# A change to a kernel

A Trainium2 kernel in Tile for eight cores. Each change is traced through the code before it is run; then its result is given, and at the end why.

## The inputs

From the reference program:

~~~python
kernel_name = 'mk_cond_resid_d2_seqx_r4_6558fc'
~~~

The reference program's inputs, by name, type and shape, before any split over the cores:

~~~text
x: bfloat16 [2, 1024, 256]
cond_256: bfloat16 [2, 64]
L0_cond_q_right: bfloat16 [4, 64]
L0_cond_spectral_gate: bfloat16 [1, 1, 1, 64]
L1_cond_Wq: bfloat16 [256, 256]
L1_cond_Wk: bfloat16 [256, 256]
L1_cond_Wv: bfloat16 [256, 256]
L1_cond_Wo: bfloat16 [256, 256]
L1_cond_g1w: bfloat16 [256, 64]
L1_cond_g1b: bfloat16 [256]
L1_cond_b1w: bfloat16 [256, 64]
L1_cond_b1b: bfloat16 [256]
L1_cond_g2w: bfloat16 [256, 64]
L1_cond_g2b: bfloat16 [256]
L1_cond_b2w: bfloat16 [256, 64]
L1_cond_b2b: bfloat16 [256]
L1_cond_gate_w: bfloat16 [1024, 256]
L1_cond_hid_w: bfloat16 [1024, 256]
L1_cond_out_w: bfloat16 [256, 1024]
~~~

## The kernel

This version passes the check below.

~~~python
import ml_dtypes
import numpy as np
from contextlib import ExitStack
import concourse.bass as bass
from concourse import mybir
from concourse.libnrt import PhysicalAddress
from concourse.replica_groups import get_dma_mask_from_physical, logical_to_physical_core_id
BF = mybir.dt.bfloat16
F32 = mybir.dt.float32
I32 = mybir.dt.int32
ACT = mybir.ActivationFunctionType
OP = mybir.AluOpType
AX = mybir.AxisListType
ET = mybir.EngineType
D_LO, D_HI = 1e-20, 1e30
def input_shard_spec():
    own = ("core_b", "hbm")
    return {
        "x": ("core_a", own, None),
        "L1_cond_gate_w": (own, None),
        "L1_cond_hid_w": (own, None),
        "L1_cond_out_w": (None, own),
    }
C_ID, C_DG, C_EYE, C_MSK, C_SEL = 0, 128, 192, 200, 208
N_SEL = 32
C_END = C_SEL + 2 * N_SEL
def _const_table():
    ls = np.array([[0, -1, -1, -1], [1, 0, -1, 1], [1, 1, 0, -1], [1, -1, 1, 0]], np.float32)
    rx = np.zeros((4, 4, 4), np.float32)
    rx[0] = np.eye(4)
    rx[1] = [[0, -1, 0, 0], [1, 0, 0, 0], [0, 0, 0, 1], [0, 0, -1, 0]]
    rx[2] = [[0, 0, -1, 0], [0, 0, 0, -1], [1, 0, 0, 0], [0, 1, 0, 0]]
    rx[3] = [[0, 0, 0, -1], [0, 0, 1, 0], [0, -1, 0, 0], [1, 0, 0, 0]]
    rx[1:] *= -1.0
    tab = np.zeros((128, C_END), np.float32)
    tab[:, C_ID:C_ID + 128] = np.eye(128)
    eye = np.eye(4)
    for p in range(128):
        jj = p // 64
        tab[p, C_DG + p % 64] = 1.0
        for i in range(4):
            for jt in range(2):
                tab[p, C_EYE + i * 2 + jt] = eye[i, 2 * jt + jj]
        tab[p, C_MSK + p // 16] = 0.25
    for jj in range(2):
        s = tab[:, C_SEL + jj * N_SEL:]
        s[0, 0:16] = eye.reshape(16)
        s[1, 0:16] = ls.reshape(16)
        for i in range(4):
            for jt in range(2):
                s[2 + i, 16 + jt * 4:20 + jt * 4] = rx[i].T[2 * jt + jj]
        s[0, 24] = s[1, 25] = 1.0
        for i in range(4):
            s[2 + i, 28 + i] = 1.0
    return tab
def kernel(tc, ins, outs):
    nc = tc.nc
    x = ins["x"].rearrange("b t d -> (b t) d")
    out = outs[0].rearrange("b t d -> (b t) d")
    W = lambda n: ins["L1_cond_" + n]
    table = nc.inline_tensor(_const_table().astype(ml_dtypes.bfloat16), name="const_table")
    pe, a, v, g, sp = nc.tensor, nc.scalar, nc.vector, nc.gpsimd, nc.sync
    with ExitStack() as es:
        cp = es.enter_context(tc.tile_pool(name="cp", bufs=1))
        wk = es.enter_context(tc.tile_pool(name="wk", bufs=2))
        pp = es.enter_context(tc.tile_pool(name="pp", bufs=4))
        ps = es.enter_context(tc.tile_pool(name="ps", bufs=2, space=bass.MemoryType.PSUM))
        po = es.enter_context(tc.tile_pool(name="po", bufs=1, space=bass.MemoryType.PSUM))
        pm = es.enter_context(tc.tile_pool(name="pm", bufs=2, space=bass.MemoryType.PSUM))
        ct = lambda shape, dt, name: cp.tile(shape, dt, name=name)
        wt_ = lambda shape, dt, name: wk.tile(shape, dt, tag=name, name=name)
        def pmt(name="pmt"):
            return pm.tile([128, 512], F32, tag="m", name=name)
        def pst(name="S"):
            return ps.tile([128, 1024], F32, tag="S", name=name)
        land = ct([128, 8, 2, 256], BF, "land")
        KR = ct([128, 3, 512], BF, "KR")
        VR = ct([128, 3, 544], BF, "VR")
        FR = ct([128, 3, 1536], BF, "FR")
        cc = es.enter_context(tc.collective(replica_groups=[list(range(8))],
                                            shared_outs=[land[:], KR[:], VR[:], FR[:]], sems=3))
        kvsem, fsem, recv = cc.sems
        main = tc.manual_schedule(engines={ET.PE, ET.Activation, ET.DVE, ET.Pool, ET.SP})
        main.__enter__()
        qn = ct([6, 64], BF, "qn")
        gt = ct([1, 64], BF, "gt")
        tab = ct([128, C_END], BF, "tab")
        xs = ct([128, 2, 256], BF, "xs")
        gw = ct([128, 4, 2, 64], BF, "gw")
        gb = ct([128, 4, 2], BF, "gb")
        tb = ct([128, 64], BF, "tb")
        wn = {n: ct([128, 2, 256], BF, n) for n in ["Wq", "Wk", "Wv", "Wo", "gate_w", "hid_w", "out_w"]}
        qp = lambda n: W(n).rearrange("(q p) d -> p q d", p=128)
        qb = lambda n: W(n).rearrange("(q p) -> p q", p=128)
        sp.dma_start(out=tab[:], in_=table[:, :])
        a.dma_start(out=qn[0:2], in_=ins["cond_256"][:, :])
        sp.dma_start(out=qn[2:6], in_=ins["L0_cond_q_right"][:, :])
        a.dma_start(out=gt[:], in_=ins["L0_cond_spectral_gate"].rearrange("a b c d -> (a b c) d"))
        sp.dma_start(out=xs[:], in_=x.rearrange("(q p) d -> p q d", p=128))
        for i, n in enumerate(["g1", "b1"]):
            g.dma_start(out=gw[:, i], in_=qp(n + "w"))
        a.dma_start(out=wn["Wq"][:], in_=qp("Wq"))
        a.dma_start(out=wn["Wk"][:], in_=qp("Wk"))
        a.dma_start(out=wn["Wv"][:], in_=qp("Wv"))
        bat = sp.snap(sp.partition_id() // 4)
        sp.dma_start(out=tb[:], in_=ins["cond_256"][bass.ds(bat, 1), :].partition_broadcast(128))
        for i, n in enumerate(["g1", "b1"]):
            sp.dma_start(out=gb[:, i], in_=qb(n + "b"))
        a.preload_act_table_set("exp_and_others")
        for n in ["gate_w", "hid_w", "out_w", "Wo"]:
            sp.dma_start(out=wn[n][:], in_=qp(n))
        for i, n in ((2, "g2"), (3, "b2")):
            sp.dma_start(out=gw[:, i], in_=qp(n + "w"))
            sp.dma_start(out=gb[:, i], in_=qb(n + "b"))
        ident = tab[:, C_ID:C_ID + 128]
        jk = ct([128, 512], BF, "jk")
        ones = ct([128, 1], BF, "ones")
        VA = ct([128, 544], BF, "VA")
        VAv = VA[:].rearrange("p (k h d) -> p k h d", k=2, h=16)
        v.memset(jk[:], 0.0)
        v.memset(ones[:], 1.0)
        mhalf = ct([128, 2], F32, "mhalf")
        v.memset(mhalf[:], -0.5)
        v.memset(VAv[:, :, :, 16:17], 1.0)
        def rsqrt(dst, src, eps):
            g.tensor_scalar(src, src, eps, None, OP.add)
            g.tensor_tensor(dst, src, mhalf[:, 0:dst.shape[1]], OP.pow)
        oA = po.tile([128, 512], F32, tag="O0", name="oA")
        oB = po.tile([128, 512], F32, tag="O1", name="oB")
        def warm(k, n=512):
            for _ in range(k):
                pe.matmul(oA[:, 0:n], jk[:, 0:128], jk[:, 0:n], start=True, stop=True)
        warm(6)
        tq = pmt("tq")
        for jj in range(2):
            r = slice(64 * jj, 64 * jj + 64)
            pe.matmul(tq[r, 0:N_SEL], qn[:], tab[0:6, C_SEL + jj * N_SEL:C_SEL + (jj + 1) * N_SEL],
                      start=True, stop=True)
        tg = pmt("tg")
        for jj in range(2):
            r = slice(64 * jj, 64 * jj + 64)
            pe.matmul(tg[r, 0:1], gt[:], ones[0:1, :], start=True, stop=True)
        qs = ct([128, N_SEL], F32, "qs")
        v.tensor_copy(qs[:], tq[:, 0:N_SEL])
        sq = ct([128, 2, 4], F32, "sq")
        q8 = qs[:, 24:32].rearrange("p (a b) -> p a b", a=2)
        v.tensor_mul(sq[:], q8, q8)
        nn = ct([128, 2], F32, "nn")
        prod = ct([128, 4, 2, 4], F32, "prod")
        Lb = qs[:, 0:16].rearrange("p (i o k) -> p i o k", i=4, o=1).broadcast_to([128, 4, 2, 4])
        Rb = qs[:, 16:24].rearrange("p (o j k) -> p o j k", o=1, j=2).broadcast_to([128, 4, 2, 4])
        M8 = ct([128, 8], F32, "M8")
        rn = ct([128, 2], F32, "rn")
        rs = ct([128, 1], F32, "rs")
        v.tensor_tensor(prod[:], Lb, Rb, OP.mult)
        v.tensor_reduce(nn[:], sq[:], AX.X, OP.add)
        rsqrt(rn[:], nn[:], 1e-8)
        v.tensor_reduce(M8[:].rearrange("p (i j) -> p i j", i=4), prod[:], AX.X, OP.add)
        v.tensor_scalar(M8[:], M8[:], tg[:, 0:1], None, OP.mult)
        v.tensor_mul(rs[:], rn[:, 0:1], rn[:, 1:2])
        M = ct([128, 4, 2], BF, "M")
        v.scalar_tensor_tensor(M[:].rearrange("p i j -> p (i j)"), M8[:], rs[:], tab[:, C_EYE:C_EYE + 8],
                               OP.mult, OP.add)
        A = ct([128, 2, 256], BF, "A")
        A2 = ct([128, 2, 256], BF, "A2")
        dg = tab[:, C_DG:C_DG + 64].rearrange("p (o c) -> p o c", o=1).broadcast_to([128, 4, 64])
        for jt in range(2):
            v.tensor_tensor(A[:, jt].rearrange("p (i c) -> p i c", i=4), dg,
                            M[:, :, jt:jt + 1].broadcast_to([128, 4, 64]), OP.mult)
        gains, gprods = [], []
        def gain_products(s):
            gp = ct([128, 4, 64], F32, f"gprod{s}")
            g.tensor_tensor(gp[:], gw[:, 2 * s:2 * s + 2].rearrange("p a q d -> p (a q) d"),
                            tb[:].rearrange("p (o d) -> p o d", o=1).broadcast_to([128, 4, 64]), OP.mult)
            gprods.append(gp)
        def gain_sums(s):
            gs = ct([128, 4], F32, f"gs{s}")
            v.tensor_reduce(gs[:], gprods[s][:], AX.X, OP.add)
            v.tensor_tensor(gs[:], gs[:], gb[:, 2 * s:2 * s + 2].rearrange("p a q -> p (a q)"), OP.add)
            gains.append(gs)
        gain_products(0)
        def transpose4(src, t16):
            for i in range(2):
                for q in range(2):
                    pe.transpose(t16[:, i * 256 + q * 128:i * 256 + q * 128 + 128],
                                 src[:, q, i * 128:(i + 1) * 128], ident)
        flat = lambda t: t.rearrange("p a b -> p (a b)")
        xT = ct([128, 2, 256], BF, "xT")
        wt = {n: ct([128, 2, 256], BF, n + "T") for n in ["Wq", "Wk", "Wv", "Wo"]}
        FW = ct([128, 3, 512], BF, "FW")
        t = pmt("txT")[:].bitcast(BF)
        transpose4(xs, t)
        a.copy(flat(xT[:]), t[:, 0:512])
        tw = pst("tw")
        tq16, tk16 = tw[:, 0:512].bitcast(BF), tw[:, 512:1024].bitcast(BF)
        transpose4(wn["Wq"], tq16)
        transpose4(wn["Wk"], tk16)
        KT = ct([128, 2, 256], BF, "KT")
        Qs = ct([128, 2, 2, 128], BF, "Qs")
        QP = ct([128, 2, 2, 8, 128], BF, "QP")
        xn = ct([128, 2, 256], BF, "xn")
        x1 = pst("x1")
        x1q = [x1[:, q * 512:q * 512 + 256] for q in range(2)]
        tsl = [slice(q * 128, (q + 1) * 128) for q in range(2)]
        for q in range(2):
            for i in range(2):
                pe.matmul(x1q[q], xT[:, i, tsl[q]], A[:, i, :], start=i == 0, stop=i == 1)
        tv16 = pmt("tv")[:].bitcast(BF)
        transpose4(wn["Wv"], tv16)
        inv1, z1 = [], []
        for q in range(2):
            junk = wt_([128, 256], BF, "junk")
            ss = wt_([128, 1], F32, "ss")
            a.activation(junk[:], x1q[q], ACT.Square, scale=1.0 / 16, accum_out=ss[:])
            inv = wt_([128, 1], F32, "inv")
            rsqrt(inv[:], ss[:], 1e-6)
            inv1.append(inv)
        v.tensor_copy(flat(wt["Wq"][:]), tq16[:, 0:512])
        v.tensor_copy(flat(wt["Wk"][:]), tk16[:, 0:512])
        a.copy(flat(wt["Wv"][:]), tv16[:, 0:512])
        for q in range(2):
            z = wt_([128, 256], BF, "z")
            v.tensor_scalar(z[:], x1q[q], inv1[q][:], None, OP.mult)
            z1.append(z)
            if q == 0:
                gain_sums(0)
        qk = [oA, oB]
        def own_norm(q):
            t16 = pmt()[:].bitcast(BF)
            for i in range(2):
                pe.transpose(t16[:, i * 128:(i + 1) * 128], z1[q][:, i * 128:(i + 1) * 128], ident)
            for i in range(2):
                v.tensor_scalar(xn[:, i, tsl[q]], t16[:, i * 128:(i + 1) * 128], gains[0][:, i:i + 1],
                                gains[0][:, 2 + i:3 + i], OP.mult, OP.add)
        def own_qk(q):
            for n, o in (("Wq", 0), ("Wk", 256)):
                for c in range(2):
                    for i in range(2):
                        pe.matmul(qk[q][:, o + c * 128:o + (c + 1) * 128], wt[n][:, i, c * 128:(c + 1) * 128],
                                  xn[:, i, tsl[q]], start=i == 0, stop=i == 1)
            a.copy(Qs[:, q], qk[q][:, 0:256].rearrange("p (c l) -> p c l", c=2))
            a.copy(KT[:, :, tsl[q]], qk[q][:, 256:512].rearrange("p (c m) -> p c m", c=2))
        def q_masks(lt, c):
            for h in range(8):
                v.tensor_scalar(QP[:, lt, c, h], Qs[:, lt, c], tab[:, C_MSK + h:C_MSK + h + 1], None, OP.mult)
        vt = {}
        def own_v(q):
            t = vt[q] = pmt()
            for i in range(2):
                pe.matmul(t[:, 0:256], xn[:, i, tsl[q]], wt["Wv"][:, i], start=i == 0, stop=i == 1)
        def own_v_out(q):
            v.tensor_copy(VAv[:, q, :, 0:16], vt[q][:, 0:256].rearrange("p (h d) -> p h d", h=16))
        def keys(slot, c, kt):
            if slot == 0:
                return KT[:, c, kt * 128:(kt + 1) * 128]
            return KR[:, slot - 1, c * 256 + kt * 128:c * 256 + kt * 128 + 128]
        def vals(slot, kt, h):
            if slot == 0:
                return VAv[:, kt, h, :]
            return VR[:, slot - 1, kt * 272 + h * 17:kt * 272 + h * 17 + 17]
        def fw(n, s):
            j = ("gate_w", "hid_w", "out_w").index(n)
            return (FW[:, j] if s == 0 else FR[:, s - 1, j * 512:(j + 1) * 512]).rearrange("p (i m) -> p i m", i=2)
        tiles = [(0, kt, lt, c) for lt in range(2) for c in range(2) for kt in range(2)]
        tiles += [(s, kt, lt, c) for lt in range(2) for s in range(1, 4) for kt in range(2) for c in range(2)]
        n = len(tiles)
        last = {lt: max(i for i, t in enumerate(tiles) if t[2] == lt) for lt in range(2)}
        first = {lt: min(i for i, t in enumerate(tiles) if t[2] == lt) for lt in range(2)}
        St, Pt, O = {}, {}, {}
        def scores(i):
            s, kt, lt, c = tiles[i]
            S = St[i] = pst()
            for hf in range(2):
                pe.matmul(S[:, hf * 512:(hf + 1) * 512], keys(s, c, kt),
                          QP[:, lt, c, hf * 4:hf * 4 + 4].rearrange("p h l -> p (h l)"), start=True, stop=True)
        def probs(i):
            P = Pt[i] = pp.tile([128, 1024], BF, tag="P", name="P")
            a.activation(P[:], St.pop(i)[:], ACT.Exp)
        def weighted(i):
            s, kt, lt, c = tiles[i]
            P = Pt.pop(i)
            if lt not in O:
                O[lt] = po.tile([128, 512], F32, tag=f"O{lt}", name=f"O{lt}")
            for hh in range(8):
                h = c * 8 + hh
                pe.matmul(O[lt][:, h * 17:(h + 1) * 17], P[:, hh * 128:(hh + 1) * 128], vals(s, kt, h),
                          start=(i == first[lt] and hh == 0), stop=(i == last[lt] and hh == 7))
        def ffn_weight(j, nm):
            t16 = pmt()[:].bitcast(BF)
            transpose4(wn[nm], t16)
            v.tensor_copy(FW[:, j], t16[:, 0:512])
        def wo_weight():
            t16 = pmt()[:].bitcast(BF)
            transpose4(wn["Wo"], t16)
            v.tensor_copy(flat(wt["Wo"][:]), t16[:, 0:512])
        def arms(engines):
            for arm in tc.SwitchCoreId(engines, n=512):
                r = arm.logical % 8
                yield arm, r, lambda d: logical_to_physical_core_id(
                    (arm.logical - r + d) % 128, arm.node_id_4, trn_type="TRN2")
        def send_to_batch(pairs, sem):
            for arm, r, phys in arms([ET.Pool]):
                for s in range(1, 4):
                    dst = phys(r // 4 * 4 + (r + s) % 4)
                    pa = PhysicalAddress.from_phys(dst, node_id=arm.node_id_4)
                    mask = get_dma_mask_from_physical(arm.pa.phys, dst)
                    for src, land_ in pairs:
                        cc.remote_dma(land_[:, 3 - s], src, remote_sem=sem, pid=pa.pnc, routing_id=pa.rid,
                                      dma_engine_mask=mask)
        OT = ct([128, 2, 256], BF, "OT")
        xn2 = ct([128, 2, 256], BF, "xn2")
        act = ct([128, 8, 256], BF, "act")
        res = ct([128, 2, 256], BF, "res")
        okt = ct([128, 2, 16], BF, "okt")
        class Tail:
            def __init__(self, lt, late, silu, hpool=True):
                self.lt, self.late, self.silu, self.hpool = lt, late, silu, hpool
                self.ls = slice(lt * 128, (lt + 1) * 128)
                self.hv = {}
            def Ov(self, c):
                return O[self.lt][:, c * 136:(c + 1) * 136].rearrange("p (h d) -> p h d", h=8)
            def norm(self, c):
                Ov = self.Ov(c)
                rec = wt_([128, 8, 1], F32, "rec")
                v.reciprocal(rec[:], Ov[:, :, 16:17])
                On = self.On = wt_([128, 128], BF, "On")
                v.tensor_tensor(On[:].rearrange("p (h d) -> p h d", h=8), Ov[:, :, 0:16],
                                rec[:].broadcast_to([128, 8, 16]), OP.mult)
            def check(self, c):
                Ov = self.Ov(c)
                ok = wt_([128, 8, 1], F32, "ok")
                v.tensor_scalar(ok[:], Ov[:, :, 16:17], D_LO, None, OP.is_ge)
                v.scalar_tensor_tensor(okt[:, self.lt, c * 8:c * 8 + 8].rearrange("p (h o) -> p h o", o=1),
                                       Ov[:, :, 16:17], D_HI, ok[:], OP.is_le, OP.mult)
            def tr(self, c):
                t16 = pmt()[:].bitcast(BF)
                pe.transpose(t16[:, 0:128], self.On[:], ident)
                v.tensor_copy(OT[:, c, self.ls], t16[:, 0:128])
            def h0(self):
                self.h = po.tile([128, 512], F32, tag="O0", name="h") if self.late and self.hpool else pmt()
                for i in range(2):
                    pe.matmul(self.h[:, 0:256], xT[:, i, self.ls], A[:, i], start=i == 0, stop=False)
            def h1(self, i):
                pe.matmul(self.h[:, 0:256], OT[:, i, self.ls], wt["Wo"][:, i], start=False, stop=i == 1)
            def rms(self):
                junk = wt_([128, 256], BF, "junk")
                ss = wt_([128, 1], F32, "ss")
                self.inv = wt_([128, 1], F32, "inv")
                a.activation(junk[:], self.h[:, 0:256], ACT.Square, scale=1.0 / 16, accum_out=ss[:])
                rsqrt(self.inv[:], ss[:], 1e-6)
                self.hb = wt_([128, 256], BF, "hb")
                v.tensor_copy(self.hb[:], self.h[:, 0:256])
            def diag(self):
                self.dg = wt_([128, 128], BF, "dgi")
                v.tensor_scalar(self.dg[:], ident, self.inv[:], None, OP.mult)
            def xn(self):
                t = pmt()
                for i in range(2):
                    pe.matmul(t[:, i * 128:(i + 1) * 128], self.hb[:, i * 128:(i + 1) * 128], self.dg[:],
                              start=True, stop=True)
                for i in range(2):
                    v.tensor_scalar(xn2[:, i, self.ls], t[:, i * 128:(i + 1) * 128], gains[1][:, i:i + 1],
                                    gains[1][:, 2 + i:3 + i], OP.mult, OP.add)
            def proj(self, nm, hf):
                if self.late:
                    if nm == "gate_w":
                        self.GH = pst("GH")
                    t = self.GH[:, 0:512] if nm == "gate_w" else self.GH[:, 512:1024]
                else:
                    t = pmt()[:]
                self.hv[nm, hf] = t
                for k in range(4):
                    w = fw(nm, hf * 2 + k // 2)
                    for i in range(2):
                        pe.matmul(t[:, k * 128:(k + 1) * 128], w[:, i, (k % 2) * 128:(k % 2) * 128 + 128],
                                  xn2[:, i, self.ls], start=i == 0, stop=i == 1)
            def nonlin(self, hf):
                e = self.e = wt_([128, 512], F32, "e")
                if self.silu:
                    a.activation(e[:], self.hv["gate_w", hf], ACT.Silu)
                else:
                    a.activation(e[:], self.hv["gate_w", hf], ACT.Tanh, scale=0.5)
            def gate(self, hf):
                k4 = lambda t: t.rearrange("p (k l) -> p k l", k=4)
                dst = act[:, hf * 4:hf * 4 + 4, self.ls]
                if self.silu:
                    v.tensor_tensor(dst, k4(self.e[:]), k4(self.hv["hid_w", hf]), OP.mult)
                    return
                s = wt_([128, 512], F32, "sil")
                v.scalar_tensor_tensor(s[:], self.e[:], 1.0, self.hv["gate_w", hf], OP.add, OP.mult)
                v.scalar_tensor_tensor(act[:, hf * 4:hf * 4 + 4, self.ls], k4(s[:]), 0.5, k4(self.hv["hid_w", hf]),
                                       OP.mult, OP.mult)
            def y0(self):
                self.y = pmt()
                for i in range(2):
                    pe.matmul(self.y[:, 0:256], xT[:, i, self.ls], A2[:, i], start=i == 0, stop=False)
                    pe.matmul(self.y[:, 0:256], OT[:, i, self.ls], wt["Wo"][:, i], start=False, stop=False)
            def y1(self, hf):
                for k in range(hf * 4, hf * 4 + 4):
                    pe.matmul(self.y[:, 0:256], act[:, k, self.ls], fw("out_w", k // 2)[:, k % 2],
                              start=False, stop=k == 7)
            def out(self):
                v.tensor_copy(res[:, self.lt], self.y[:, 0:256])
            def ffn(self):
                self.proj("gate_w", 0)
                self.nonlin(0)
                self.proj("hid_w", 0)
                self.gate(0)
                self.proj("gate_w", 1)
                self.nonlin(1)
                self.proj("hid_w", 1)
                self.gate(1)
                self.y0()
                self.y1(0)
                self.y1(1)
                self.out()
        TA, TB = Tail(0, False, False), Tail(1, True, True)
        slots = {i: [] for i in range(n)}
        def at(i, *fs):
            slots[i] += fs
        at(1, lambda: q_masks(1, 0))
        at(3, lambda: q_masks(1, 1))
        at(4, lambda: ffn_weight(0, "gate_w"))
        at(5, lambda: ffn_weight(1, "hid_w"))
        at(6, lambda: ffn_weight(2, "out_w"))
        at(7, wo_weight, lambda: gain_sums(1))
        b = last[0]
        at(b, lambda: TA.norm(0))
        at(b + 1, lambda: TA.tr(0), lambda: TA.norm(1), lambda: TA.check(0))
        at(b + 2, lambda: TA.tr(1), TA.h0, lambda: TA.h1(0), lambda: TA.check(1))
        at(b + 3, lambda: TA.h1(1))
        at(b + 4, TA.rms)
        at(b + 5, TA.diag)
        at(b + 6, TA.xn)
        at(b + 7, lambda: TA.proj("gate_w", 0))
        at(b + 8, lambda: TA.proj("hid_w", 0), lambda: TA.nonlin(0))
        at(b + 9, lambda: TA.gate(0), lambda: TA.proj("gate_w", 1))
        at(b + 10, lambda: TA.proj("hid_w", 1), lambda: TA.nonlin(1))
        at(b + 11, lambda: TA.gate(1), TA.y0, lambda: TA.y1(0))
        at(n - 2, TB.h0)
        own_norm(0)
        own_qk(0)
        own_norm(1)
        own_qk(1)
        q_masks(0, 0)
        scores(0)
        scores(1)
        own_v(0)
        own_v(1)
        q_masks(0, 1)
        own_v_out(0)
        own_v_out(1)
        for i in range(n):
            probs(i)
            if i + 2 < n:
                scores(i + 2)
            weighted(i)
            for f in slots[i]:
                f()
            if i == 0:
                send_to_batch(((KT[:].rearrange("p c m -> p (c m)"), KR), (VA[:], VR)), kvsem)
                cc.wait_inc(kvsem, 6 * 16, acquire=[KR[:], VR[:]])
                g.tensor_scalar(A2[:], A[:], 2.0, None, OP.mult)
                gain_products(1)
            if i == 8:
                send_to_batch(((FW[:].rearrange("p j m -> p (j m)"), FR),), fsem)
                cc.wait_inc(fsem, 3 * 16, acquire=[FR[:]])
        a.preload_act_table_set("silu_and_others")
        TB.norm(0)
        TB.tr(0)
        TB.norm(1)
        TB.tr(1)
        TB.h1(0)
        TB.h1(1)
        TB.rms()
        TA.y1(1)
        TA.out()
        TB.check(0)
        TB.check(1)
        TB.diag()
        TB.xn()
        fl = pmt()
        pe.matmul(fl[0:1, 0:32], ones[:], okt[:].rearrange("p a h -> p (a h)"), start=True, stop=True)
        cnt = ct([1, 1], F32, "cnt")
        cnti = ct([1, 1], I32, "cnti")
        v.tensor_reduce(cnt[:], fl[0:1, 0:32], AX.X, OP.add)
        v.tensor_copy(cnti[:], cnt[:])
        TB.ffn()
        main.__exit__(None, None, None)
        good = nc.values_load(cnti[0:1, 0:1], min_val=0, max_val=4096)
        with tc.If(good < 4096):
            for lt in range(2):
                O[lt] = po.tile([128, 512], F32, tag=f"O{lt}", name=f"Of{lt}")
                for h in range(16):
                    c, hh = h // 8, h % 8
                    S = pst()
                    for s in range(4):
                        mv = KT[:, c, :] if s == 0 else KR[:, s - 1, c * 256:c * 256 + 256]
                        pe.matmul(S[:, s * 256:(s + 1) * 256], QP[:, lt, c, hh], mv, start=True, stop=True)
                    mx = wt_([128, 1], F32, "mx")
                    v.tensor_reduce(mx[:], S[:], AX.X, OP.max)
                    v.tensor_scalar(mx[:], mx[:], -1.0, None, OP.mult)
                    P = pp.tile([128, 1024], BF, tag="P", name="P")
                    a.activation(P[:], S[:], ACT.Exp, bias=mx[:])
                    t16 = pmt()[:].bitcast(BF)
                    for k in range(8):
                        pe.transpose(t16[:, k * 128:(k + 1) * 128], P[:, k * 128:(k + 1) * 128], ident)
                    PT = pp.tile([128, 1024], BF, tag="P", name="PT")
                    v.tensor_copy(PT[:], t16)
                    for k in range(8):
                        pe.matmul(O[lt][:, h * 17:(h + 1) * 17], PT[:, k * 128:(k + 1) * 128], vals(k // 2, k % 2, h),
                                  start=(h == 0 and k == 0), stop=(h == 15 and k == 7))
                T = Tail(lt, True, True, hpool=False)
                T.norm(0)
                T.tr(0)
                T.norm(1)
                T.tr(1)
                T.h0()
                T.h1(0)
                T.h1(1)
                T.rms()
                T.diag()
                T.xn()
                T.ffn()
        for arm, r, phys in arms([ET.Pool, ET.SP]):
            root = phys(0)
            if r == 0:
                cc.wait_entry_barrier(synchronizes=[land[:]])
                nrecv = sum(get_dma_mask_from_physical(phys(s), root).bit_count() for s in range(1, 8))
                cc.wait_inc(recv, nrecv, acquire=[land[:]])
                sp.dma_start(out=out[0:256, :].rearrange("(q p) d -> p q d", p=128), in_=res[:])
                sp.dma_start(out=out[256:2048, :].rearrange("(r q p) d -> p (r q) d", p=128, q=2),
                             in_=land[:, 1:8].rearrange("p r q d -> p (r q) d"))
            else:
                pa = PhysicalAddress.from_phys(root, node_id=arm.node_id_4)
                mask = get_dma_mask_from_physical(arm.pa.phys, root)
                cc.remote_dma(land[:, r], res[:], remote_sem=recv, pid=pa.pnc, routing_id=pa.rid,
                              dma_engine_mask=mask)
~~~

## The check

Each version is built for the chip and then run in the instruction-level simulator with its race detector on. The run must end, and the outputs must be finite and agree with the reference within bounds. A version can fail by a data race, a semaphore race, a deadlock, NaN or inf, wrong values, a read of memory that it has not written, or a refusal by the build. The simulator fills memory that was never written with NaN and refuses most reads of bytes that still belong to an earlier tile. Tile gives a tile its slot at its first write; tiles of one tag take their slots in the order in which the code first writes them, while other ready work may be reordered; a deadlock over slots is found when the kernel is built.

## Change 1, to the kernel above

~~~diff
--- before.py
+++ after.py
@@ -73,13 +73,16 @@
             return pm.tile([128, 512], F32, tag="m", name=name)
         def pst(name="S"):
             return ps.tile([128, 1024], F32, tag="S", name=name)
-        land = ct([128, 8, 2, 256], BF, "land")
+        landA = ct([128, 8, 256], BF, "landA")
+        landB = ct([128, 8, 258], BF, "landB")
+        landR = ct([128, 8, 256], BF, "landR")
+        v.memset(landB[:, :, 256:257], 1.0)
         KR = ct([128, 3, 512], BF, "KR")
         VR = ct([128, 3, 544], BF, "VR")
         FR = ct([128, 3, 1536], BF, "FR")
         cc = es.enter_context(tc.collective(replica_groups=[list(range(8))],
-                                            shared_outs=[land[:], KR[:], VR[:], FR[:]], sems=3))
-        kvsem, fsem, recv = cc.sems
+                                            shared_outs=[landA[:], landB[:], landR[:], KR[:], VR[:], FR[:]], sems=5))
+        kvsem, fsem, semA, semB, semR = cc.sems
         main = tc.manual_schedule(engines={ET.PE, ET.Activation, ET.DVE, ET.Pool, ET.SP})
         main.__enter__()
         qn = ct([6, 64], BF, "qn")
@@ -119,18 +122,22 @@
         VAv = VA[:].rearrange("p (k h d) -> p k h d", k=2, h=16)
         v.memset(jk[:], 0.0)
         v.memset(ones[:], 1.0)
-        mhalf = ct([128, 2], F32, "mhalf")
+        jones = ct([128, 128], BF, "jones")
+        v.memset(jones[:], 1.0)
+        mhalf = ct([128, 1], F32, "mhalf")
         v.memset(mhalf[:], -0.5)
         v.memset(VAv[:, :, :, 16:17], 1.0)
         def rsqrt(dst, src, eps):
-            g.tensor_scalar(src, src, eps, None, OP.add)
-            g.tensor_tensor(dst, src, mhalf[:, 0:dst.shape[1]], OP.pow)
+            v.tensor_scalar(src, src, eps, None, OP.add)
+            g.tensor_tensor(dst, src, mhalf[:], OP.pow)
         oA = po.tile([128, 512], F32, tag="O0", name="oA")
         oB = po.tile([128, 512], F32, tag="O1", name="oB")
         def warm(k, n=512):
             for _ in range(k):
                 pe.matmul(oA[:, 0:n], jk[:, 0:128], jk[:, 0:n], start=True, stop=True)
         warm(6)
+        mf = ct([128, 8], F32, "mf")
+        g.tensor_copy(mf[:], tab[:, C_MSK:C_MSK + 8])
         tq = pmt("tq")
         for jj in range(2):
             r = slice(64 * jj, 64 * jj + 64)
@@ -152,12 +159,14 @@
         M8 = ct([128, 8], F32, "M8")
         rn = ct([128, 2], F32, "rn")
         rs = ct([128, 1], F32, "rs")
+        pr = ct([128, 1], F32, "pr")
+        v.tensor_reduce(nn[:], sq[:], AX.X, OP.add)
         v.tensor_tensor(prod[:], Lb, Rb, OP.mult)
-        v.tensor_reduce(nn[:], sq[:], AX.X, OP.add)
-        rsqrt(rn[:], nn[:], 1e-8)
+        v.tensor_scalar(rn[:], nn[:], 1e-8, None, OP.add)
         v.tensor_reduce(M8[:].rearrange("p (i j) -> p i j", i=4), prod[:], AX.X, OP.add)
+        v.tensor_mul(pr[:], rn[:, 0:1], rn[:, 1:2])
+        g.tensor_tensor(rs[:], pr[:], mhalf[:], OP.pow)
         v.tensor_scalar(M8[:], M8[:], tg[:, 0:1], None, OP.mult)
-        v.tensor_mul(rs[:], rn[:, 0:1], rn[:, 1:2])
         M = ct([128, 4, 2], BF, "M")
         v.scalar_tensor_tensor(M[:].rearrange("p i j -> p (i j)"), M8[:], rs[:], tab[:, C_EYE:C_EYE + 8],
                                OP.mult, OP.add)
@@ -202,47 +211,58 @@
         x1 = pst("x1")
         x1q = [x1[:, q * 512:q * 512 + 256] for q in range(2)]
         tsl = [slice(q * 128, (q + 1) * 128) for q in range(2)]
+        warm(2, 256)
         for q in range(2):
             for i in range(2):
                 pe.matmul(x1q[q], xT[:, i, tsl[q]], A[:, i, :], start=i == 0, stop=i == 1)
         tv16 = pmt("tv")[:].bitcast(BF)
         transpose4(wn["Wv"], tv16)
-        inv1, z1 = [], []
+        warm(5, 256)
+        ss1 = [wt_([128, 1], F32, "ss") for q in range(2)]
+        inv1 = [wt_([128, 1], F32, "inv") for q in range(2)]
         for q in range(2):
             junk = wt_([128, 256], BF, "junk")
-            ss = wt_([128, 1], F32, "ss")
-            a.activation(junk[:], x1q[q], ACT.Square, scale=1.0 / 16, accum_out=ss[:])
-            inv = wt_([128, 1], F32, "inv")
-            rsqrt(inv[:], ss[:], 1e-6)
-            inv1.append(inv)
+            a.activation(junk[:], x1q[q], ACT.Square, scale=1.0 / 16, accum_out=ss1[q][:])
         v.tensor_copy(flat(wt["Wq"][:]), tq16[:, 0:512])
         v.tensor_copy(flat(wt["Wk"][:]), tk16[:, 0:512])
         a.copy(flat(wt["Wv"][:]), tv16[:, 0:512])
-        for q in range(2):
+        rsqrt(inv1[0][:], ss1[0][:], 1e-6)
+        gain_sums(0)
+        rsqrt(inv1[1][:], ss1[1][:], 1e-6)
+        z1 = []
+        def own_z(q):
             z = wt_([128, 256], BF, "z")
             v.tensor_scalar(z[:], x1q[q], inv1[q][:], None, OP.mult)
             z1.append(z)
-            if q == 0:
-                gain_sums(0)
         qk = [oA, oB]
-        def own_norm(q):
-            t16 = pmt()[:].bitcast(BF)
+        zt = {}
+        def own_zt(q):
+            zt[q] = pmt()[:].bitcast(BF)
             for i in range(2):
-                pe.transpose(t16[:, i * 128:(i + 1) * 128], z1[q][:, i * 128:(i + 1) * 128], ident)
-            for i in range(2):
-                v.tensor_scalar(xn[:, i, tsl[q]], t16[:, i * 128:(i + 1) * 128], gains[0][:, i:i + 1],
-                                gains[0][:, 2 + i:3 + i], OP.mult, OP.add)
-        def own_qk(q):
-            for n, o in (("Wq", 0), ("Wk", 256)):
-                for c in range(2):
-                    for i in range(2):
-                        pe.matmul(qk[q][:, o + c * 128:o + (c + 1) * 128], wt[n][:, i, c * 128:(c + 1) * 128],
-                                  xn[:, i, tsl[q]], start=i == 0, stop=i == 1)
-            a.copy(Qs[:, q], qk[q][:, 0:256].rearrange("p (c l) -> p c l", c=2))
-            a.copy(KT[:, :, tsl[q]], qk[q][:, 256:512].rearrange("p (c m) -> p c m", c=2))
-        def q_masks(lt, c):
-            for h in range(8):
-                v.tensor_scalar(QP[:, lt, c, h], Qs[:, lt, c], tab[:, C_MSK + h:C_MSK + h + 1], None, OP.mult)
+                pe.transpose(zt[q][:, i * 128:(i + 1) * 128], z1[q][:, i * 128:(i + 1) * 128], ident)
+        def own_xn(q, i, eng):
+            src, gi, bi = zt[q][:, i * 128:(i + 1) * 128], gains[0][:, i:i + 1], gains[0][:, 2 + i:3 + i]
+            if eng is a:
+                a.activation(xn[:, i, tsl[q]], src, ACT.Identity, scale=gi, bias=bi)
+            else:
+                v.tensor_scalar(xn[:, i, tsl[q]], src, gi, bi, OP.mult, OP.add)
+        def own_qk(q, nm):
+            o = 0 if nm == "Wq" else 256
+            for c in range(2):
+                for i in range(2):
+                    pe.matmul(qk[q][:, o + c * 128:o + (c + 1) * 128], wt[nm][:, i, c * 128:(c + 1) * 128],
+                              xn[:, i, tsl[q]], start=i == 0, stop=i == 1)
+        def own_q_out(q, eng):
+            (a.copy if eng is a else v.tensor_copy)(Qs[:, q], qk[q][:, 0:256].rearrange("p (c l) -> p c l", c=2))
+        def own_k_out(q, eng):
+            (a.copy if eng is a else v.tensor_copy)(KT[:, :, tsl[q]], qk[q][:, 256:512].rearrange("p (c m) -> p c m", c=2))
+        def q_masks(lt, c, hs, eng):
+            for h in hs:
+                m = tab[:, C_MSK + h:C_MSK + h + 1]
+                if eng is a:
+                    a.activation(QP[:, lt, c, h], Qs[:, lt, c], ACT.Copy, scale=mf[:, h:h + 1])
+                else:
+                    eng.tensor_scalar(QP[:, lt, c, h], Qs[:, lt, c], m, None, OP.mult)
         vt = {}
         def own_v(q):
             t = vt[q] = pmt()
@@ -261,21 +281,25 @@
         def fw(n, s):
             j = ("gate_w", "hid_w", "out_w").index(n)
             return (FW[:, j] if s == 0 else FR[:, s - 1, j * 512:(j + 1) * 512]).rearrange("p (i m) -> p i m", i=2)
-        tiles = [(0, kt, lt, c) for lt in range(2) for c in range(2) for kt in range(2)]
+        tiles = [(0, kt, lt, c) for lt in range(2) for kt in range(2) for c in range(2)]
         tiles += [(s, kt, lt, c) for lt in range(2) for s in range(1, 4) for kt in range(2) for c in range(2)]
         n = len(tiles)
         last = {lt: max(i for i, t in enumerate(tiles) if t[2] == lt) for lt in range(2)}
         first = {lt: min(i for i, t in enumerate(tiles) if t[2] == lt) for lt in range(2)}
         St, Pt, O = {}, {}, {}
-        def scores(i):
+        def scores(i, hfs=(0, 1)):
             s, kt, lt, c = tiles[i]
-            S = St[i] = pst()
-            for hf in range(2):
+            if i not in St:
+                St[i] = pst()
+            S = St[i]
+            for hf in hfs:
                 pe.matmul(S[:, hf * 512:(hf + 1) * 512], keys(s, c, kt),
                           QP[:, lt, c, hf * 4:hf * 4 + 4].rearrange("p h l -> p (h l)"), start=True, stop=True)
         def probs(i):
             P = Pt[i] = pp.tile([128, 1024], BF, tag="P", name="P")
-            a.activation(P[:], St.pop(i)[:], ACT.Exp)
+            S = St.pop(i)
+            for w in ((0, 512), (512, 1024)) if i == 0 else ((0, 1024),):
+                a.activation(P[:, w[0]:w[1]], S[:, w[0]:w[1]], ACT.Exp)
         def weighted(i):
             s, kt, lt, c = tiles[i]
             P = Pt.pop(i)
@@ -310,20 +334,21 @@
         OT = ct([128, 2, 256], BF, "OT")
         xn2 = ct([128, 2, 256], BF, "xn2")
         act = ct([128, 8, 256], BF, "act")
-        res = ct([128, 2, 256], BF, "res")
+        resA = ct([128, 256], BF, "resA")
+        resB = ct([128, 258], BF, "resB")
         okt = ct([128, 2, 16], BF, "okt")
         class Tail:
             def __init__(self, lt, late, silu, hpool=True):
                 self.lt, self.late, self.silu, self.hpool = lt, late, silu, hpool
                 self.ls = slice(lt * 128, (lt + 1) * 128)
-                self.hv = {}
+                self.hv, self.On, self.e = {}, {}, {}
             def Ov(self, c):
                 return O[self.lt][:, c * 136:(c + 1) * 136].rearrange("p (h d) -> p h d", h=8)
             def norm(self, c):
                 Ov = self.Ov(c)
                 rec = wt_([128, 8, 1], F32, "rec")
                 v.reciprocal(rec[:], Ov[:, :, 16:17])
-                On = self.On = wt_([128, 128], BF, "On")
+                On = self.On[c] = wt_([128, 128], BF, "On")
                 v.tensor_tensor(On[:].rearrange("p (h d) -> p h d", h=8), Ov[:, :, 0:16],
                                 rec[:].broadcast_to([128, 8, 16]), OP.mult)
             def check(self, c):
@@ -334,7 +359,7 @@
                                        Ov[:, :, 16:17], D_HI, ok[:], OP.is_le, OP.mult)
             def tr(self, c):
                 t16 = pmt()[:].bitcast(BF)
-                pe.transpose(t16[:, 0:128], self.On[:], ident)
+                pe.transpose(t16[:, 0:128], self.On[c][:], ident)
                 v.tensor_copy(OT[:, c, self.ls], t16[:, 0:128])
             def h0(self):
                 self.h = po.tile([128, 512], F32, tag="O0", name="h") if self.late and self.hpool else pmt()
@@ -346,10 +371,15 @@
                 junk = wt_([128, 256], BF, "junk")
                 ss = wt_([128, 1], F32, "ss")
                 self.inv = wt_([128, 1], F32, "inv")
-                a.activation(junk[:], self.h[:, 0:256], ACT.Square, scale=1.0 / 16, accum_out=ss[:])
+                self.hb = wt_([128, 256], BF, "hb")
+                if self.late:
+                    a.activation(junk[:], self.h[:, 0:256], ACT.Square, scale=1.0 / 16, accum_out=ss[:])
+                    v.tensor_copy(self.hb[:], self.h[:, 0:256])
+                else:
+                    v.tensor_copy(self.hb[:], self.h[:, 0:256])
+                    v.scalar_tensor_tensor(junk[:], self.hb[:], 1.0 / 256, self.hb[:], OP.mult, OP.mult,
+                                           accum_out=ss[:])
                 rsqrt(self.inv[:], ss[:], 1e-6)
-                self.hb = wt_([128, 256], BF, "hb")
-                v.tensor_copy(self.hb[:], self.h[:, 0:256])
             def diag(self):
                 self.dg = wt_([128, 128], BF, "dgi")
                 v.tensor_scalar(self.dg[:], ident, self.inv[:], None, OP.mult)
@@ -359,10 +389,13 @@
                     pe.matmul(t[:, i * 128:(i + 1) * 128], self.hb[:, i * 128:(i + 1) * 128], self.dg[:],
                               start=True, stop=True)
                 for i in range(2):
-                    v.tensor_scalar(xn2[:, i, self.ls], t[:, i * 128:(i + 1) * 128], gains[1][:, i:i + 1],
-                                    gains[1][:, 2 + i:3 + i], OP.mult, OP.add)
+                    src, gi, bi = t[:, i * 128:(i + 1) * 128], gains[1][:, i:i + 1], gains[1][:, 2 + i:3 + i]
+                    if self.late and i == 1:
+                        a.activation(xn2[:, i, self.ls], src, ACT.Identity, scale=gi, bias=bi)
+                    else:
+                        v.tensor_scalar(xn2[:, i, self.ls], src, gi, bi, OP.mult, OP.add)
             def proj(self, nm, hf):
-                if self.late:
+                if self.late or hf == 1:
                     if nm == "gate_w":
                         self.GH = pst("GH")
                     t = self.GH[:, 0:512] if nm == "gate_w" else self.GH[:, 512:1024]
@@ -375,19 +408,19 @@
                         pe.matmul(t[:, k * 128:(k + 1) * 128], w[:, i, (k % 2) * 128:(k % 2) * 128 + 128],
                                   xn2[:, i, self.ls], start=i == 0, stop=i == 1)
             def nonlin(self, hf):
-                e = self.e = wt_([128, 512], F32, "e")
-                if self.silu:
+                e = self.e[hf] = wt_([128, 512], F32, "e")
+                if self.silu or hf == 1:
                     a.activation(e[:], self.hv["gate_w", hf], ACT.Silu)
                 else:
                     a.activation(e[:], self.hv["gate_w", hf], ACT.Tanh, scale=0.5)
             def gate(self, hf):
                 k4 = lambda t: t.rearrange("p (k l) -> p k l", k=4)
                 dst = act[:, hf * 4:hf * 4 + 4, self.ls]
-                if self.silu:
-                    v.tensor_tensor(dst, k4(self.e[:]), k4(self.hv["hid_w", hf]), OP.mult)
+                if self.silu or hf == 1:
+                    v.tensor_tensor(dst, k4(self.e[hf][:]), k4(self.hv["hid_w", hf]), OP.mult)
                     return
                 s = wt_([128, 512], F32, "sil")
-                v.scalar_tensor_tensor(s[:], self.e[:], 1.0, self.hv["gate_w", hf], OP.add, OP.mult)
+                v.scalar_tensor_tensor(s[:], self.e[hf][:], 1.0, self.hv["gate_w", hf], OP.add, OP.mult)
                 v.scalar_tensor_tensor(act[:, hf * 4:hf * 4 + 4, self.ls], k4(s[:]), 0.5, k4(self.hv["hid_w", hf]),
                                        OP.mult, OP.mult)
             def y0(self):
@@ -400,15 +433,20 @@
                     pe.matmul(self.y[:, 0:256], act[:, k, self.ls], fw("out_w", k // 2)[:, k % 2],
                               start=False, stop=k == 7)
             def out(self):
-                v.tensor_copy(res[:, self.lt], self.y[:, 0:256])
+                if not self.late:
+                    v.tensor_copy(resA[:], self.y[:, 0:256])
+                    return
+                dst = (resA, resB)[self.lt]
+                a.copy(dst[:, 0:128], self.y[:, 0:128])
+                v.tensor_copy(dst[:, 128:256], self.y[:, 128:256])
             def ffn(self):
                 self.proj("gate_w", 0)
+                self.proj("hid_w", 0)
                 self.nonlin(0)
-                self.proj("hid_w", 0)
                 self.gate(0)
                 self.proj("gate_w", 1)
+                self.proj("hid_w", 1)
                 self.nonlin(1)
-                self.proj("hid_w", 1)
                 self.gate(1)
                 self.y0()
                 self.y1(0)
@@ -418,42 +456,58 @@
         slots = {i: [] for i in range(n)}
         def at(i, *fs):
             slots[i] += fs
-        at(1, lambda: q_masks(1, 0))
-        at(3, lambda: q_masks(1, 1))
+        at(1, lambda: q_masks(1, 0, range(8), v))
+        at(2, lambda: q_masks(1, 1, range(8), v))
         at(4, lambda: ffn_weight(0, "gate_w"))
         at(5, lambda: ffn_weight(1, "hid_w"))
         at(6, lambda: ffn_weight(2, "out_w"))
         at(7, wo_weight, lambda: gain_sums(1))
         b = last[0]
-        at(b, lambda: TA.norm(0))
-        at(b + 1, lambda: TA.tr(0), lambda: TA.norm(1), lambda: TA.check(0))
+        at(b, lambda: TA.norm(0), lambda: TA.norm(1))
+        at(b + 1, lambda: TA.tr(0), lambda: TA.check(0))
         at(b + 2, lambda: TA.tr(1), TA.h0, lambda: TA.h1(0), lambda: TA.check(1))
-        at(b + 3, lambda: TA.h1(1))
-        at(b + 4, TA.rms)
+        at(b + 3, lambda: TA.h1(1), TA.rms)
         at(b + 5, TA.diag)
         at(b + 6, TA.xn)
         at(b + 7, lambda: TA.proj("gate_w", 0))
-        at(b + 8, lambda: TA.proj("hid_w", 0), lambda: TA.nonlin(0))
-        at(b + 9, lambda: TA.gate(0), lambda: TA.proj("gate_w", 1))
-        at(b + 10, lambda: TA.proj("hid_w", 1), lambda: TA.nonlin(1))
-        at(b + 11, lambda: TA.gate(1), TA.y0, lambda: TA.y1(0))
-        at(n - 2, TB.h0)
-        own_norm(0)
-        own_qk(0)
-        own_norm(1)
-        own_qk(1)
-        q_masks(0, 0)
-        scores(0)
+        at(b + 8, lambda: TA.proj("hid_w", 0))
+        at(b + 9, lambda: TA.nonlin(0), lambda: TA.gate(0))
+        own_z(0)
+        own_zt(0)
+        own_xn(0, 0, v)
+        own_xn(0, 1, a)
+        own_z(1)
+        own_qk(0, "Wq")
+        own_qk(0, "Wk")
+        own_zt(1)
+        own_q_out(0, a)
+        own_k_out(0, a)
+        q_masks(0, 0, range(4), v)
+        q_masks(0, 0, (4, 5), a)
+        q_masks(0, 0, (6, 7), g)
+        scores(0, (0,))
+        own_xn(1, 0, v)
+        own_xn(1, 1, v)
+        own_qk(1, "Wk")
+        own_qk(1, "Wq")
+        scores(0, (1,))
+        own_v(0)
+        q_masks(0, 1, range(5), v)
+        q_masks(0, 1, range(5, 8), g)
+        own_k_out(1, v)
         scores(1)
-        own_v(0)
+        own_v_out(0)
         own_v(1)
-        q_masks(0, 1)
-        own_v_out(0)
+        own_q_out(1, v)
         own_v_out(1)
         for i in range(n):
             probs(i)
             if i + 2 < n:
                 scores(i + 2)
+            if i == n - 1:
+                TB.h0()
+                TA.proj("gate_w", 1)
+                TA.proj("hid_w", 1)
             weighted(i)
             for f in slots[i]:
                 f()
@@ -467,25 +521,60 @@
                 cc.wait_inc(fsem, 3 * 16, acquire=[FR[:]])
         a.preload_act_table_set("silu_and_others")
         TB.norm(0)
+        TB.norm(1)
         TB.tr(0)
-        TB.norm(1)
+        TB.h1(0)
         TB.tr(1)
-        TB.h1(0)
         TB.h1(1)
         TB.rms()
+        TA.nonlin(1)
+        TA.gate(1)
+        TA.y0()
+        TA.y1(0)
+        TB.diag()
+        TB.xn()
+        TB.proj("gate_w", 0)
+        TB.proj("hid_w", 0)
+        TB.nonlin(0)
         TA.y1(1)
         TA.out()
+        TB.proj("gate_w", 1)
+        TB.proj("hid_w", 1)
+        TB.nonlin(1)
+        TB.gate(0)
+        TB.y0()
+        TB.y1(0)
+        TB.gate(1)
+        TB.y1(1)
+        TB.out()
+        def send_to_root(land_, src, sem, arm, r, phys):
+            root = phys(0)
+            pa = PhysicalAddress.from_phys(root, node_id=arm.node_id_4)
+            cc.remote_dma(land_[:, r], src, remote_sem=sem, pid=pa.pnc, routing_id=pa.rid,
+                          dma_engine_mask=get_dma_mask_from_physical(arm.pa.phys, root))
+        def root_wait(land_, sem, phys):
+            nrecv = sum(get_dma_mask_from_physical(phys(s), phys(0)).bit_count() for s in range(1, 8))
+            cc.wait_inc(sem, nrecv, acquire=[land_[:, 1:8]])
+        halves = out.rearrange("(r q p) d -> q p r d", p=128, q=2)
+        def store(q, own, land_):
+            sp.dma_start(out=halves[q][:, 0], in_=own[:, 0:256])
+            sp.dma_start(out=halves[q][:, 1:8], in_=land_[:, 1:8, 0:256])
+        for arm, r, phys in arms([ET.Pool, ET.SP]):
+            if r == 0:
+                cc.wait_entry_barrier(synchronizes=[landA[:]])
+                root_wait(landA, semA, phys)
+                store(0, resA, landA)
+            else:
+                send_to_root(landA, resA[:], semA, arm, r, phys)
         TB.check(0)
         TB.check(1)
-        TB.diag()
-        TB.xn()
         fl = pmt()
-        pe.matmul(fl[0:1, 0:32], ones[:], okt[:].rearrange("p a h -> p (a h)"), start=True, stop=True)
-        cnt = ct([1, 1], F32, "cnt")
+        pe.matmul(fl[:, 0:32], jones[:], okt[:].rearrange("p a h -> p (a h)"), start=True, stop=True)
+        cnt = ct([128, 1], F32, "cnt")
         cnti = ct([1, 1], I32, "cnti")
-        v.tensor_reduce(cnt[:], fl[0:1, 0:32], AX.X, OP.add)
-        v.tensor_copy(cnti[:], cnt[:])
-        TB.ffn()
+        v.tensor_reduce(cnt[:], fl[:, 0:32], AX.X, OP.add)
+        v.tensor_copy(cnti[:], cnt[0:1])
+        v.tensor_scalar(resB[:, 256:258], cnt[:].broadcast_to([128, 2]), 4095.5, None, OP.is_ge)
         main.__exit__(None, None, None)
         good = nc.values_load(cnti[0:1, 0:1], min_val=0, max_val=4096)
         with tc.If(good < 4096):
@@ -523,16 +612,21 @@
                 T.xn()
                 T.ffn()
         for arm, r, phys in arms([ET.Pool, ET.SP]):
-            root = phys(0)
             if r == 0:
-                cc.wait_entry_barrier(synchronizes=[land[:]])
-                nrecv = sum(get_dma_mask_from_physical(phys(s), root).bit_count() for s in range(1, 8))
-                cc.wait_inc(recv, nrecv, acquire=[land[:]])
-                sp.dma_start(out=out[0:256, :].rearrange("(q p) d -> p q d", p=128), in_=res[:])
-                sp.dma_start(out=out[256:2048, :].rearrange("(r q p) d -> p (r q) d", p=128, q=2),
-                             in_=land[:, 1:8].rearrange("p r q d -> p (r q) d"))
+                cc.wait_entry_barrier(synchronizes=[landB[:]])
+                root_wait(landB, semB, phys)
+                store(1, resB, landB)
+                root_wait(landR, semR, phys)
             else:
-                pa = PhysicalAddress.from_phys(root, node_id=arm.node_id_4)
-                mask = get_dma_mask_from_physical(arm.pa.phys, root)
-                cc.remote_dma(land[:, r], res[:], remote_sem=recv, pid=pa.pnc, routing_id=pa.rid,
-                              dma_engine_mask=mask)
+                send_to_root(landB, resB[:], semB, arm, r, phys)
+                send_to_root(landR, resA[:], semR, arm, r, phys)
+        v.tensor_copy(landB[0:1, 0:1, 256:257].rearrange("p r d -> p (r d)"), resB[0:1, 256:257])
+        allok = ct([1, 1], F32, "allok")
+        alloki = ct([1, 1], I32, "alloki")
+        v.tensor_reduce(allok[:], landB[0:1, :, 256], AX.X, OP.min)
+        v.tensor_copy(alloki[:], allok[:])
+        fine = nc.values_load(alloki[0:1, 0:1], engines=[ET.SP], min_val=0, max_val=1)
+        with tc.If(fine < 1):
+            for arm, r, phys in arms([ET.SP]):
+                if r == 0:
+                    store(0, resA, landR)
~~~

### Trace

1. The diff, hunk by hunk.
 - `land` becomes `landA`, `landB` (258 columns) and `landR`; column 256 of `landB` is memset; five semaphores.
 - `jones` is added, `mhalf` becomes [128,1], the add in `rsqrt` moves to DVE, `mf` is added.
 - The `rs` arithmetic is reordered; extra `warm` calls write `oA`.
 - The own-row norm, Q/K and masks are split over DVE, ACT and Pool (tags z, ss, inv, m).
 - `tiles` runs kt before c; `scores` and `probs` can go by halves.
 - `res` becomes `resA` and `resB`; `On` and `e` are kept per index; `rms`, `xn`, `proj`, `nonlin`, `gate`, `out` change (tags S, m, e).
 - The tail schedule is interleaved; lt 0 is sent early; the count becomes 128 rows with a flag in `resB[:, 256:258]`.
 - The final arms send B and a second copy of A; a last `If` rewrites half 0.

2. Pool operands. `rsqrt` now receives only [128,1] sources (`ss`), so `mhalf[:]` matches. The two-column use is gone: `rn = nn + 1e-8`, `pr = rn0*rn1`, `rs = pr^-0.5`, equal to the old product of two inverse roots. `rn`, `pr` and `rs` are all SBUF tiles, and Pool touches no PSUM here. `mf` copies `tab[:, 192+8=200:208]`, which the table DMA writes first. The Pool masks read `Qs`, `tab` and write `QP`, all SBUF.

3. ACT operands. `ACT.Copy, scale=mf[:, h:h + 1]` uses an fp32 [128,1] pointer; Identity takes `gains` columns the same way. The Trainium skill's ScalarE page says scale and bias may be per-partition pointers and that copy and identity sit in every table set, so neither function forces a wrong table. Whether Pool takes the bf16 pointer `m` is not stated by the Trainium skill; DVE already reads that column in bf16, and nothing printed refuses it.

4. Could a tile order in tag S lock up? First writes: tw, x1, S0, S1, S2... with two slots. S0 takes tw's slot, whose readers are the Wq and Wk copies, placed before. S1 takes x1's slot; its last reader `own_z(1)` stands before `scores(1)` and needs only `inv1[1]`. No cycle.

5. Tag m at the start: tq, tg, txT, tv, zt0, zt1, vt0, vt1. zt0 takes txT's slot, freed by the xT copy. zt1 takes tv's, freed by ACT's Wv copy. vt0 needs zt0 read by DVE and ACT, both earlier. vt1 needs zt1, read by `own_xn(1, 0, v)` and `own_xn(1, 1, v)`, earlier. Closed.

6. Are keys and masks ready? `scores(0,(0,))` uses heads 0..3 (DVE) and `KT[:, 0, 0:128]` from `own_k_out(0, a)`. `scores(0,(1,))` needs heads 4,5 from ACT and 6,7 from Pool, issued before. With the new order tile 1 is (0,0,0,1): `KT[:, 1, 0:128]` and `QP[0,1]`, heads 0..4 DVE and 5..7 Pool, all before `scores(1)`. Tile 2 is (0,1,0,0) and needs `own_k_out(1, v)`, before the loop.

7. Row tile 1: tile 4 = (0,0,1,0) is scored at i=2, and `q_masks(1,0)` is in slot 1. Tile 5 = (0,0,1,1) is scored at i=3, and its masks moved from slot 3 to slot 2, which runs before i=3. The moved line is what makes the reordering safe. The send at i=0 follows both K copies and both V copies.

8. PSUM accumulation: `first[0]=0`, `last[0]=19`, `first[1]=4`, `last[1]=31`; one start per O bank. The extra warm matmuls write `oA` before `own_qk(0)` restarts its groups. `own_qk(1,"Wk")` before Wq finishes each pair before the next start. The skill's PSUM page says a start clears bits and not data, so the finished columns survive.

9. Tail, b=19. `norm(0)` and `norm(1)` at 19 hold two `On` tiles; tag On has two slots, and `tr` at 20 and 21 free them. `rms` at 22 for lt 0 squares `hb` with scale 1/256 and accumulates into fp32 `ss`; 1/256 equals (1/16)². Gate and hid for half 0 are two m tiles at 26 and 27, read at 28; no m tile is first written between.

10. At i=31: `probs(31)` comes first, then `TB.h0` in O0 (O[0] last read by `check(1)` at 21), then TA's GH in S30's slot, freed by `probs(30)`. TB's first GH takes S31's slot. TB's second GH takes TA's, whose last reader `TA.gate(1)` is earlier in the DVE order. Tag e: TA1, TB0, TB1 over two slots; TB1 reuses TA1, already consumed. Tag m: tr0, tr1, TA.y, xn t, TB.y, fl; TB.y can take the slot of xn t, last read in `TB.xn()`, which precedes `TB.y0()`. No PE instruction waits on a later one. `TA.nonlin(1)` uses Silu after the silu preload; half 0 uses Tanh at 28, with the exp set.

11. Is everything sent written? `resA` is all 256 columns by `TA.out`. `resB` gets 0:128 by ACT, 128:256 by DVE, 256:258 by the flag. `jones` makes every row of `fl` the column sum, so `cnt` is 4096 on all rows and the flag 1.0. `cnti` reads row 0.

12. Landing. `halves[q][:, 1:8]` is [128,7,256], matching `land_[:, 1:8, 0:256]`; row index r·256+q·128+p is as before. Each stream has its own semaphore, so a later A copy cannot meet `semA`. `nrecv` repeats the mask count over seven senders.

13. Does the memset race with remote writes to `landB[:, r]`? It precedes `tc.collective(...)`, whose `shared_outs` names `landB[:]`, and the root waits on the entry barrier with `synchronizes=[landB[:]]`. On that reading peers write only after entry. `landR` has no local write before its arrival, and its read follows `root_wait(landR, semR, phys)`. The lack of a `synchronizes` for `landR` stays a question of the builder that no printed line turns into a failure.

14. The final flags: `landB[0:1, :, 256]` reads eight values. Rows 1..7 are memset to 1.0 and, on the root, replaced by arrivals under the acquire; row 0 is copied from `resB`. No column 257 is read. Min is 1, so the `If` is skipped. The SP-only value guards an SP-only arm.

15. Were the fallback taken, `resA` would be rewritten after its early send; that is a tracked write after read, and `landR` carries the new copy.

16. SBUF growth is about 4.5 KB against a small total. The riskiest new access is the memset of `landB`, closed by its place before the collective and by the barrier. Residual risk lies in builder rules for Pool's bf16 scalar and the missing `landR` barrier. The forecast is a pass.

Verdict before the run: it passes the check (chance of passing: 73 in 100).

### Result

The version passed the check.

## Why change 1 passed

A near version deadlocked:

~~~text
concourse.bass_interp.DeadlockException: Deadlock detected!
Tile pmt_5494 (needed by I-5495, InstMatmult from kernel.py::362) is waiting for a slot of tag 'm' of pool 'pm' (bufs=2); all of that tag's slots are held by pmt_5457, pmt_5476.
If the tiles on a line above must be live at the same time, raise bufs= for their tag or give some of them another tag.
Core 0, ins I-5496, InstTensorCopy from kernel.py::363 deadlocked waiting for instruction I-5495, InstMatmult from kernel.py::362 to complete in instruction I-5496
Core 0, ins I-5497, InstMatmult from kernel.py::310 deadlocked waiting for instruction I-5495, InstMatmult from kernel.py::362 to start in instruction I-5497
[cut]
~~~

From that version to this one (the hunks that bear on the fault; 6 others are left out):

~~~diff
--- before.py
+++ after.py
@@ -396,5 +396,5 @@
                         v.tensor_scalar(xn2[:, i, self.ls], src, gi, bi, OP.mult, OP.add)
             def proj(self, nm, hf):
-                if self.late:
+                if self.late or hf == 1:
                     if nm == "gate_w":
                         self.GH = pst("GH")
@@ -473,6 +473,4 @@
         at(b + 8, lambda: TA.proj("hid_w", 0))
         at(b + 9, lambda: TA.nonlin(0), lambda: TA.gate(0))
-        at(b + 10, lambda: TA.proj("gate_w", 1))
-        at(b + 11, lambda: TA.proj("hid_w", 1))
         own_z(0)
         own_zt(0)
@@ -508,7 +506,7 @@
                 scores(i + 2)
             if i == n - 1:
-                TB.norm(0)
                 TB.h0()
-                TB.tr(0)
+                TA.proj("gate_w", 1)
+                TA.proj("hid_w", 1)
             weighted(i)
             for f in slots[i]:
@@ -523,6 +521,8 @@
                 cc.wait_inc(fsem, 3 * 16, acquire=[FR[:]])
         a.preload_act_table_set("silu_and_others")
+        TB.norm(0)
+        TB.norm(1)
+        TB.tr(0)
         TB.h1(0)
-        TB.norm(1)
         TB.tr(1)
         TB.h1(1)
~~~

The weak point is pool `pm`, tag `m`, which has two slots. `TA.proj("gate_w", 1)` and `TA.proj("hid_w", 1)` write results that stay live until `TA.nonlin(1)` and `TA.gate(1)` have read them, and both stand after `TB.rms()`. Before that, `TB.tr(0)` and `TB.tr(1)` each need an `m` tile.

The line `if self.late or hf == 1:` puts the gate and hid projections of TA's half 1 into one `pst("GH")` tile of tag `S`. At i = 31 that tile can take the slot freed by `probs(30)`, so both `m` slots stay open to the transposes.

The near version had `if self.late:`, so TA's half 1 took two `pmt()` tiles at `b + 10` and `b + 11`. `TB.tr(0)` then asked for a third. The message fits: I-5495, the transpose in `tr`, waits for tag `m` while pmt_5457 and pmt_5476 hold all its slots; counting tiles and instructions back from pmt_5494 lands on those two projections. I-5496, the copy out of that transpose, waits on I-5495, and `TA.gate(1)`, which would free a slot, follows that copy on DVE. I-5497, likely a `weighted` matmul, is queued behind on PE.

Moving `TB.tr(0)` after the loop would not have sufficed alone, since it still precedes `TA.gate(1)` (not run). The deciding rule, that a tile waits for a free slot of its tag, is in the message and the check's text.

The trace in hindsight. The forecast was right. Step 10 decided it: TA's half 1 in the S30 slot, then the `m` sequence tr0, tr1, TA.y, xn t, TB.y, fl, each with a free slot. It did not say how close `m` came to running out.

Recounted: b = 19, n = 32, 128 × 32 = 4096, and SBUF growth near 4.4 KB. The pass settles, for the checker, the doubts in steps 3 and 13 over Pool's bf16 pointer and the missing `landR` barrier; on a chip both are not run. Step 15's fallback is also not run with a good count, and its tracked ordering rested on a reading of the builder.

To carry over. When work is reordered so that tiles stay live longer, list every later first write of the same tag up to their last reader, and check that the slots suffice or that the long-lived tiles use a tag with room.
